# Two-layer cross-attention kernel, first FFN: weight absolute sums shared between the Vector and Scalar engines, w2 column sums moved into the first batch iteration

A Trainium2 kernel in raw Bass, reviewed for correctness before it was run.

## The reference

~~~python
import numpy as np
import jax
import jax.numpy as jnp
def _softmax(x, axis=-1):
    return jax.nn.softmax(x, axis=axis)
def _gelu(x):
    return jax.nn.gelu(x, approximate=True)
def _silu(x):
    return jax.nn.silu(x)
def _sigmoid(x):
    return jax.nn.sigmoid(x)
def _layernorm(x, axis=-1, eps=1e-05):
    m = jnp.mean(x, axis=axis, keepdims=True)
    v = jnp.var(x, axis=axis, keepdims=True)
    return (x - m) / jnp.sqrt(v + eps)
def _scatter_add(tgt, idx, src, axis=0):
    return tgt.at[idx].add(src)
def _segment_sum(src, seg, n):
    return jax.ops.segment_sum(src, seg, n)
kernel_name = 'mk_xattn_ffn_d2_seqx_r2_24097a'
def setup_inputs(seed: int=0):
    np.random.seed(seed)
    _w = jnp.asarray
    def _rec_inputs():
        import jax
        import jax.numpy as jnp
        _rk = jax.random.key(seed)
        x = 0.0003765 + 1 * jax.random.normal(jax.random.fold_in(_rk, 1), (8, 512, 512), jnp.float32)
        _lenS = 512 - jax.random.randint(jax.random.fold_in(_rk, 7), (8,), 0, max(1, 512 // 4) + 1, jnp.int32)
        _lenS2 = 77 - jax.random.randint(jax.random.fold_in(_rk, 8), (8,), 0, max(1, 77 // 4) + 1, jnp.int32)
        _ctx_1024P = jax.random.normal(jax.random.fold_in(_rk, 11), (8, 16, 512), jnp.float32)
        _ctx_1024c = jax.random.dirichlet(jax.random.fold_in(_rk, 511), 0.3 * jnp.ones((16,), jnp.float32), (8, 77))
        _ctx_1024t = jnp.einsum('bsk,bkd->bsd', _ctx_1024c, _ctx_1024P)
        _ctx_1024t = _ctx_1024t * jax.lax.rsqrt(jnp.mean(jnp.square(_ctx_1024t)) + 1e-12) * 0.953939
        ctx_1024 = -0.000292821 + 1.00034 * (_ctx_1024t + 0.3 * jax.random.normal(jax.random.fold_in(_rk, 611), (8, 77, 512), jnp.float32))
        _validS = jnp.arange(512)[None, :] < _lenS[:, None]
        _validS2 = jnp.arange(77)[None, :] < _lenS2[:, None]
        _causal = jnp.tril(jnp.ones((512, 512), dtype=bool))
        mask_Bx1xSxS2_ik1 = jnp.where(jnp.broadcast_to(_validS2[:, None, None, :], (8, 1, 512, 77)), 1, 0).astype(jnp.int32)
        return (x, ctx_1024, mask_Bx1xSxS2_ik1)
    x, ctx_1024, mask_Bx1xSxS2_ik1 = _rec_inputs()
    def _L0_xattn_setup():
        import jax, jax.numpy as jnp
        import numpy as np
        EMBED_DIM = 512
        HEADS = 16
        HEAD_DIM = EMBED_DIM // HEADS
        N, SEQ = (2, 1024)
        key = jax.random.key(seed)
        ks = jax.random.split(key, 9)
        s = 1.0 / np.sqrt(HEAD_DIM)
        inp = {'values': jax.random.normal(ks[0], (N, SEQ, EMBED_DIM), jnp.float32), 'keys': jax.random.normal(ks[1], (N, SEQ, EMBED_DIM), jnp.float32), 'query': jax.random.normal(ks[2], (N, SEQ, EMBED_DIM), jnp.float32), 'mask': jax.random.randint(ks[3], (N, 1, SEQ, SEQ), 0, 2, jnp.int32), 'Wv': jax.random.normal(ks[4], (HEAD_DIM, HEAD_DIM), jnp.float32) * s, 'Wk': jax.random.normal(ks[5], (HEAD_DIM, HEAD_DIM), jnp.float32) * s, 'Wq': jax.random.normal(ks[6], (HEAD_DIM, HEAD_DIM), jnp.float32) * s, 'Wo': jax.random.normal(ks[7], (EMBED_DIM, EMBED_DIM), jnp.float32) * (1.0 / np.sqrt(EMBED_DIM)), 'bo': jax.random.normal(ks[8], (EMBED_DIM,), jnp.float32) * 0.01}
        return inp
    _L0_xattn_all = _L0_xattn_setup()
    _L0_xattn_in = {k: v for k, v in _L0_xattn_all.items() if k in ('Wv', 'Wk', 'Wq', 'Wo', 'bo')}
    del _L0_xattn_all
    def _L0_ffn_setup():
        import jax, jax.numpy as jnp
        import numpy as np
        B, S, D_MODEL, D_HIDDEN = (4, 1024, 512, 2048)
        def act_quant(x):
            scale = 127.0 / jnp.clip(jnp.max(jnp.abs(x), axis=-1, keepdims=True), 1e-05)
            return jnp.clip(jnp.round(x * scale), -128, 127) / scale
        def weight_quant(w):
            scale = 1.0 / jnp.clip(jnp.mean(jnp.abs(w)), 1e-05)
            return jnp.clip(jnp.round(w * scale), -1, 1) / scale
        def bit_linear(x, w):
            xq = x + jax.lax.stop_gradient(act_quant(x) - x)
            wq = w + jax.lax.stop_gradient(weight_quant(w) - w)
            return jnp.einsum('bsd,hd->bsh', xq, wq)
        def depthwise_conv1d(x_bcl, w, b):
            y = jax.lax.conv_general_dilated(x_bcl, w, window_strides=(1,), padding=[(1, 1)], dimension_numbers=('NCH', 'OIH', 'NCH'), feature_group_count=x_bcl.shape[1])
            return y + b[None, :, None]
        key = jax.random.key(seed)
        ks = jax.random.split(key, 5)
        lim1 = 1.0 / np.sqrt(D_MODEL)
        lim2 = 1.0 / np.sqrt(D_HIDDEN)
        limc = 1.0 / np.sqrt(3.0)
        return {'x': jax.random.normal(ks[0], (B, S, D_MODEL), dtype=jnp.float32), 'w1': jax.random.uniform(ks[1], (D_HIDDEN, D_MODEL), jnp.float32, -lim1, lim1), 'conv_w': jax.random.uniform(ks[2], (D_HIDDEN, 1, 3), jnp.float32, -limc, limc), 'conv_b': jax.random.uniform(ks[3], (D_HIDDEN,), jnp.float32, -limc, limc), 'w2': jax.random.uniform(ks[4], (D_MODEL, D_HIDDEN), jnp.float32, -lim2, lim2)}
    _L0_ffn_all = _L0_ffn_setup()
    _L0_ffn_in = {k: v for k, v in _L0_ffn_all.items() if k in ('w1', 'conv_w', 'conv_b', 'w2')}
    del _L0_ffn_all
    def _L1_xattn_setup():
        import jax, jax.numpy as jnp
        import numpy as np
        B, S, D, H, DK = (4, 1024, 512, 16, 64)
        def _proj(x, W, b):
            y = jnp.einsum('bsd,ed->bse', x, W) + b
            return y.reshape(x.shape[0], x.shape[1], H, DK).transpose(0, 2, 1, 3)
        key = jax.random.key(seed)
        ks = jax.random.split(key, 10)
        scale = 1.0 / np.sqrt(D)
        return {'input_Q': jax.random.normal(ks[0], (B, S, D), jnp.float32), 'input_K': jax.random.normal(ks[1], (B, S, D), jnp.float32), 'input_V': jax.random.normal(ks[2], (B, S, D), jnp.float32), 'Wq': jax.random.normal(ks[3], (H * DK, D), jnp.float32) * scale, 'bq': jax.random.normal(ks[4], (H * DK,), jnp.float32) * scale, 'Wk': jax.random.normal(ks[5], (H * DK, D), jnp.float32) * scale, 'bk': jax.random.normal(ks[6], (H * DK,), jnp.float32) * scale, 'Wv': jax.random.normal(ks[7], (H * DK, D), jnp.float32) * scale, 'bv': jax.random.normal(ks[8], (H * DK,), jnp.float32) * scale, 'Wo': jax.random.normal(ks[9], (D, H * DK), jnp.float32) * scale}
    _L1_xattn_all = _L1_xattn_setup()
    _L1_xattn_in = {k: v for k, v in _L1_xattn_all.items() if k in ('Wq', 'bq', 'Wk', 'bk', 'Wv', 'bv', 'Wo')}
    del _L1_xattn_all
    def _L1_ffn_setup():
        import jax, jax.numpy as jnp
        import numpy as np
        NUM_EXPERTS = 8
        TOP_K = 2
        MOE_DIM = 1024
        def _moe_forward(x, moe_router, moe_w13, moe_w2):
            b, s, d = x.shape
            x_flat = x.reshape(b * s, d)
            router_logits = jnp.einsum('td,de->te', x_flat, moe_router)
            topk_logits, topk_idx = jax.lax.top_k(router_logits, TOP_K)
            topk_weights = jax.nn.softmax(topk_logits, axis=-1).astype(x.dtype)
            tokens = x_flat.shape[0]
            expert_ids = topk_idx.reshape(tokens * TOP_K)
            dispatch_weights = topk_weights.reshape(tokens * TOP_K)
            sort_idx = jnp.argsort(expert_ids, axis=0)
            token_ids = jnp.arange(tokens * TOP_K, dtype=jnp.int32) // TOP_K
            token_ids_sort = token_ids[sort_idx]
            x_sort = x_flat[token_ids_sort]
            w_sort = dispatch_weights[sort_idx].astype(x_flat.dtype)
            group_sizes = jnp.bincount(expert_ids, length=NUM_EXPERTS).astype(jnp.int32)
            w13_out = jax.lax.ragged_dot(x_sort, moe_w13, group_sizes)
            gate, up = jnp.split(w13_out, [MOE_DIM], axis=-1)
            hidden = jax.nn.silu(gate) * up
            out_dispatch = jax.lax.ragged_dot(hidden, moe_w2, group_sizes)
            out_flat = jnp.zeros_like(x_flat).at[token_ids_sort].add(out_dispatch * w_sort[:, None], mode='drop')
            return out_flat.reshape(b, s, d)
        key = jax.random.key(seed)
        k1, k2, k3, k4 = jax.random.split(key, 4)
        B, S, D = (4, 1024, 512)
        x = jax.random.normal(k1, (B, S, D), dtype=jnp.float32)
        moe_router = jax.random.normal(k2, (D, NUM_EXPERTS), dtype=jnp.float32) * 0.02
        moe_w13 = jax.random.normal(k3, (NUM_EXPERTS, D, 2 * MOE_DIM), dtype=jnp.float32) * 0.02
        moe_w2 = jax.random.normal(k4, (NUM_EXPERTS, MOE_DIM, D), dtype=jnp.float32) * 0.02
        return {'x': x, 'moe_router': moe_router, 'moe_w13': moe_w13, 'moe_w2': moe_w2}
    _L1_ffn_all = _L1_ffn_setup()
    _L1_ffn_in = {k: v for k, v in _L1_ffn_all.items() if k in ('moe_router', 'moe_w13', 'moe_w2')}
    del _L1_ffn_all
    return {'x': x, 'ctx_1024': ctx_1024, 'mask_Bx1xSxS2_ik1': mask_Bx1xSxS2_ik1, 'L0_xattn_Wv': _L0_xattn_in['Wv'], 'L0_xattn_Wk': _L0_xattn_in['Wk'], 'L0_xattn_Wq': _L0_xattn_in['Wq'], 'L0_xattn_Wo': _L0_xattn_in['Wo'], 'L0_xattn_bo': _L0_xattn_in['bo'], 'L0_ffn_w1': _L0_ffn_in['w1'], 'L0_ffn_conv_w': _L0_ffn_in['conv_w'], 'L0_ffn_conv_b': _L0_ffn_in['conv_b'], 'L0_ffn_w2': _L0_ffn_in['w2'], 'L1_xattn_Wq': _L1_xattn_in['Wq'], 'L1_xattn_bq': _L1_xattn_in['bq'], 'L1_xattn_Wk': _L1_xattn_in['Wk'], 'L1_xattn_bk': _L1_xattn_in['bk'], 'L1_xattn_Wv': _L1_xattn_in['Wv'], 'L1_xattn_bv': _L1_xattn_in['bv'], 'L1_xattn_Wo': _L1_xattn_in['Wo'], 'L1_ffn_moe_router': _L1_ffn_in['moe_router'], 'L1_ffn_moe_w13': _L1_ffn_in['moe_w13'], 'L1_ffn_moe_w2': _L1_ffn_in['moe_w2']}
def reference(x, ctx_1024, mask_Bx1xSxS2_ik1, L0_xattn_Wv, L0_xattn_Wk, L0_xattn_Wq, L0_xattn_Wo, L0_xattn_bo, L0_ffn_w1, L0_ffn_conv_w, L0_ffn_conv_b, L0_ffn_w2, L1_xattn_Wq, L1_xattn_bq, L1_xattn_Wk, L1_xattn_bk, L1_xattn_Wv, L1_xattn_bv, L1_xattn_Wo, L1_ffn_moe_router, L1_ffn_moe_w13, L1_ffn_moe_w2):
    import jax
    import jax.numpy as jnp
    def _L0_xattn_ref(values, keys, query, mask, Wv, Wk, Wq, Wo, bo):
        import jax, jax.numpy as jnp
        import numpy as np
        EMBED_DIM = 512
        HEADS = 16
        HEAD_DIM = EMBED_DIM // HEADS
        N, SEQ = (2, 1024)
        n, q_len = (query.shape[0], query.shape[1])
        v_len, k_len = (values.shape[1], keys.shape[1])
        v = values.reshape(n, v_len, HEADS, HEAD_DIM)
        k = keys.reshape(n, k_len, HEADS, HEAD_DIM)
        q = query.reshape(n, q_len, HEADS, HEAD_DIM)
        v = jnp.einsum('nlhd,ed->nlhe', v, Wv)
        k = jnp.einsum('nlhd,ed->nlhe', k, Wk)
        q = jnp.einsum('nlhd,ed->nlhe', q, Wq)
        energy = jnp.einsum('nqhd,nkhd->nhqk', q, k)
        energy = jnp.where(mask == 0, jnp.float32(-1e+20), energy)
        attention = jax.nn.softmax(energy / jnp.sqrt(jnp.float32(EMBED_DIM)), axis=3)
        out = jnp.einsum('nhql,nlhd->nqhd', attention, v).reshape(n, q_len, EMBED_DIM)
        out = out @ Wo.T + bo
        return out
    def _L0_ffn_ref(x, w1, conv_w, conv_b, w2):
        import jax, jax.numpy as jnp
        import numpy as np
        B, S, D_MODEL, D_HIDDEN = (4, 1024, 512, 2048)
        def act_quant(x):
            scale = 127.0 / jnp.clip(jnp.max(jnp.abs(x), axis=-1, keepdims=True), 1e-05)
            return jnp.clip(jnp.round(x * scale), -128, 127) / scale
        def weight_quant(w):
            scale = 1.0 / jnp.clip(jnp.mean(jnp.abs(w)), 1e-05)
            return jnp.clip(jnp.round(w * scale), -1, 1) / scale
        def bit_linear(x, w):
            xq = x + jax.lax.stop_gradient(act_quant(x) - x)
            wq = w + jax.lax.stop_gradient(weight_quant(w) - w)
            return jnp.einsum('bsd,hd->bsh', xq, wq)
        def depthwise_conv1d(x_bcl, w, b):
            y = jax.lax.conv_general_dilated(x_bcl, w, window_strides=(1,), padding=[(1, 1)], dimension_numbers=('NCH', 'OIH', 'NCH'), feature_group_count=x_bcl.shape[1])
            return y + b[None, :, None]
        h = bit_linear(x, w1)
        h = depthwise_conv1d(h.transpose(0, 2, 1), conv_w, conv_b)
        h = h.transpose(0, 2, 1)
        h = jax.nn.silu(h)
        return bit_linear(h, w2)
    def _L1_xattn_ref(input_Q, input_K, input_V, Wq, bq, Wk, bk, Wv, bv, Wo):
        import jax, jax.numpy as jnp
        import numpy as np
        B, S, D, H, DK = (4, 1024, 512, 16, 64)
        def _proj(x, W, b):
            y = jnp.einsum('bsd,ed->bse', x, W) + b
            return y.reshape(x.shape[0], x.shape[1], H, DK).transpose(0, 2, 1, 3)
        Q = _proj(input_Q, Wq, bq)
        K = _proj(input_K, Wk, bk)
        V = _proj(input_V, Wv, bv)
        scores = jnp.einsum('bhqd,bhkd->bhqk', Q, K) / np.sqrt(DK).astype(np.float32)
        attn = jax.nn.softmax(scores, axis=-1)
        context = jnp.einsum('bhqk,bhkd->bhqd', attn, V)
        context = context.transpose(0, 2, 1, 3).reshape(input_Q.shape[0], -1, H * DK)
        return jnp.einsum('bse,de->bsd', context, Wo)
    def _L1_ffn_ref(x, moe_router, moe_w13, moe_w2):
        import jax, jax.numpy as jnp
        import numpy as np
        NUM_EXPERTS = 8
        TOP_K = 2
        MOE_DIM = 1024
        def _moe_forward(x, moe_router, moe_w13, moe_w2):
            b, s, d = x.shape
            x_flat = x.reshape(b * s, d)
            router_logits = jnp.einsum('td,de->te', x_flat, moe_router)
            topk_logits, topk_idx = jax.lax.top_k(router_logits, TOP_K)
            topk_weights = jax.nn.softmax(topk_logits, axis=-1).astype(x.dtype)
            tokens = x_flat.shape[0]
            expert_ids = topk_idx.reshape(tokens * TOP_K)
            dispatch_weights = topk_weights.reshape(tokens * TOP_K)
            sort_idx = jnp.argsort(expert_ids, axis=0)
            token_ids = jnp.arange(tokens * TOP_K, dtype=jnp.int32) // TOP_K
            token_ids_sort = token_ids[sort_idx]
            x_sort = x_flat[token_ids_sort]
            w_sort = dispatch_weights[sort_idx].astype(x_flat.dtype)
            group_sizes = jnp.bincount(expert_ids, length=NUM_EXPERTS).astype(jnp.int32)
            w13_out = jax.lax.ragged_dot(x_sort, moe_w13, group_sizes)
            gate, up = jnp.split(w13_out, [MOE_DIM], axis=-1)
            hidden = jax.nn.silu(gate) * up
            out_dispatch = jax.lax.ragged_dot(hidden, moe_w2, group_sizes)
            out_flat = jnp.zeros_like(x_flat).at[token_ids_sort].add(out_dispatch * w_sort[:, None], mode='drop')
            return out_flat.reshape(b, s, d)
        return _moe_forward(x, moe_router, moe_w13, moe_w2)
    x = x + _L0_xattn_ref(ctx_1024, ctx_1024, _layernorm(x, axis=-1), mask_Bx1xSxS2_ik1, L0_xattn_Wv, L0_xattn_Wk, L0_xattn_Wq, L0_xattn_Wo, L0_xattn_bo)
    x = x + _L0_ffn_ref(_layernorm(x, axis=-1), L0_ffn_w1, L0_ffn_conv_w, L0_ffn_conv_b, L0_ffn_w2)
    x = x + _L1_xattn_ref(_layernorm(x, axis=-1), ctx_1024, ctx_1024, L1_xattn_Wq, L1_xattn_bq, L1_xattn_Wk, L1_xattn_bk, L1_xattn_Wv, L1_xattn_bv, L1_xattn_Wo)
    x = x + _L1_ffn_ref(_layernorm(x, axis=-1), L1_ffn_moe_router, L1_ffn_moe_w13, L1_ffn_moe_w2)
    return x
_drawn_inputs = setup_inputs
def setup_inputs(seed=0):
    import zlib
    import numpy as np
    out = dict(_drawn_inputs(seed))
    spreads = {}
    factors = {'L0_xattn_bo': 7.418, 'L1_xattn_bq': 5.244, 'L1_xattn_bk': 8.0}
    for name, (base, spread) in spreads.items():
        noise = np.random.default_rng([zlib.crc32(name.encode()), seed]).standard_normal(out[name].shape)
        drawn = base * np.exp(spread * noise) if base else spread * noise
        out[name] = jnp.asarray(drawn.astype(out[name].dtype))
    for name, factor in factors.items():
        out[name] = (out[name] * factor).astype(out[name].dtype)
    return out
~~~

## The kernel before

This version passed the check below.

Parts that the change does not touch are left out, as marked.

~~~python
from contextlib import ExitStack
import numpy as np
import concourse.bass as bass
from concourse import mybir
F32 = mybir.dt.float32
BF16 = mybir.dt.bfloat16
F16 = mybir.dt.float16
I32 = mybir.dt.int32
U32 = mybir.dt.uint32
ALU = mybir.AluOpType
ACT = mybir.ActivationFunctionType
AX = mybir.AxisListType
P = 128
B, S, D = 8, 512, 512
KEYS = 77
H = 16
TPS = S // P
NT = B * TPS
KD = D // P
BK = B * KEYS
HALF = H // 2
EPS = 1e-5
MAGIC = 12582912.0
MASKED = -1e20
OFFSET = 1536.0
WHOLE = 2.0 ** 23 + 0x6600
class Chain:
    def __init__(self, engine, sem, base=0):
        self.engine, self.sem, self.base, self.n = engine, sem, base, 0
    def __call__(self, instruction):
        self.n += 1
        instruction.then_inc(self.sem, 1)
        self.engine.wait_ge(self.sem, self.base + self.n)
def at_least(engine, sem, value):
    if not (isinstance(value, int) and value <= 0):
        engine.wait_ge(sem, value)
class Signals:
# ... lines 38 to 41 left out
    def __call__(self, name):
        self.taken.append(self.nc.alloc_semaphore(name=self.prefix + name))
# ... lines 44 to 48 left out
class Core:
    def __init__(self, nc, stack):
        sb = lambda name, shape, dt: stack.enter_context(nc.sbuf_tensor(name, shape, dt))
# ... lines 52 to 57 left out
        self.ident_bf = sb("ident_bf", [P, P], BF16)
def row_stats(nc, core, stats, rows, chain, t):
    chain(nc.vector.bn_stats(stats[:, :], rows))
    chain(nc.vector.tensor_copy(core.stats[:, t, :], stats[:, :]))
def norm_on_dve(nc, dve, core, chain, variance_ready, root_ready):
    var, root, work, mean, gap = (core.norm_tmp[:, i, :] for i in range(5))
    st = core.stats
# ... lines 65 to 78 left out
NORM_STEPS = 8
# ... lines 80 to 82 left out
def context(nc, core, x_in, w, bv_row, keys0, values0, keys1_out, values1_out):
    QUARTERS = 4
    per = NT // QUARTERS
    DH = 32
    CH = {0: D // P, 1: 2 * D // P}
    BANKS = 8
    FULL_BLOCKS, REST = divmod(BK, P)
    BLOCKS = FULL_BLOCKS + 1
    with ExitStack() as stack:
        sb = lambda name, shape, dt=F32: stack.enter_context(nc.sbuf_tensor("c_" + name, shape, dt))
        sem = stack.enter_context(Signals(nc, "c_"))
        bank = [stack.enter_context(nc.psum_tensor(f"c_bank{i}", [P, 512], F32)) for i in range(BANKS)]
# ... lines 95 to 168 left out
        def _(pe):
            pe.wait_ge(small_in, 16 * 5)
            nc.tensor.matmul(bank[BANKS - 1][:, 0:DH], wk4[:, :, :].rearrange("e j d -> e (j d)"), wq[:, :],
                             start=True, stop=True).then_inc(wkq_ready, 1)
            pe.wait_ge(wkq_placed, 4)
            pe.wait_ge(ctx_in, 32)
# ... lines 175 to 243 left out
def attention0(nc, core, keys, values, w):
    CH = 4
    ROWS_OF = 4
    DH = P // ROWS_OF
    SCALE = float(1.0 / np.sqrt(np.float32(D)))
    QUARTER = CH * KEYS
    with ExitStack() as stack:
        sb = lambda name, shape, dt=F32: stack.enter_context(nc.sbuf_tensor("a0_" + name, shape, dt))
        pb = lambda name, shape, dt=F32: stack.enter_context(nc.psum_tensor("a0_" + name, shape, dt))
        sem = lambda name: stack.enter_context(nc.semaphore("a0_" + name))
# ... lines 254 to 291 left out
        def _(sp):
# ... lines 293 to 295 left out
            target, source, arrived = w["ahead"]
            sp.dma_start(target, source).then_inc(arrived, 16)
        @block.gpsimd
        def _(pool):
# ... lines 300 to 376 left out
        def _(act):
            norm_on_act(nc, act, core, variance_ready, root_ready)
            act.wait_ge(steps, NORM_STEPS)
            def norm(t):
                if t >= 2:
# ... lines 382 to 403 left out
            def mixed(t):
# ... lines 405 to 408 left out
                nc.scalar.activation(mixed_t[:, t % 2, :, :], bank(u)[:, :].rearrange("p (c n) -> p c n", c=CH),
                                     ACT.Copy).then_inc(unit_copied, 1)
            norm(0)
            norm(1)
# ... lines 413 to 428 left out
        def _(dve):
# ... lines 430 to 433 left out
            def shift(t, half):
# ... lines 435 to 443 left out
                dve.wait_ge(biased, 2 * t + half + 1)
                nc.vector.tensor_reduce(top[:, half, :], heads(now), AX.X, ALU.max).then_inc(topped, 1)
                dve.wait_ge(topped, 2 * t + half + 1)
                nc.vector.tensor_tensor(heads(now), heads(now), top[:, half, :].unsqueeze(2).broadcast_to(
                    [P, HALF, KEYS]), ALU.subtract).then_inc(shifted, 1)
            def invert(t, half):
                sums = total[:, t % 2, half, :]
                dve.wait_ge(exp_done, 2 * t + half + 1)
                if t >= 2:
                    dve.wait_ge(probs_ready, 2 * (t - 2) + half + 1)
                nc.vector.tensor_reduce(sums, heads(e[:, t % 2, half, :]), AX.X, ALU.add).then_inc(summed, 1)
                dve.wait_ge(summed, 2 * t + half + 1)
                nc.vector.reciprocal(sums, sums).then_inc(inverted, 1)
            def add(t):
                dve.wait_ge(bo_added, t + 1)
# ... lines 459 to 476 left out
def attention1(nc, core, plan, w):
    CH = 8
    HPC = H // CH
    DH = P // HPC
    QUARTERS = 4
    PER = H // QUARTERS
    SCALE = float(1.0 / np.sqrt(np.float32(DH)))
    WIDTH = PER * KEYS
    E = EXPERTS
    SENT = 4
    LATE = NT - 2 * TPS
    GROUPS = [tuple(range(t, t + TPS)) for t in range(0, LATE, TPS)] + [(t, t + 1) for t in range(LATE, NT, 2)]
    EARLY = 6
    SPLIT_AT = NT - TPS
    SPREAD = 32
    with ExitStack() as stack:
        sb = lambda name, shape, dt=F32: stack.enter_context(nc.sbuf_tensor("a1_" + name, shape, dt))
        pb = lambda name, shape, dt=F32: stack.enter_context(nc.psum_tensor("a1_" + name, shape, dt))
        sem = lambda name: stack.enter_context(nc.semaphore("a1_" + name))
# ... lines 496 to 591 left out
        STEPS = NT + 6
        TAIL = NT + 3
# ... lines 594 to 596 left out
        unit, copied, low, turned_at = {}, {}, {}, {}
        def place(key, by_act=True, by_dve=True):
            unit[key] = len(unit)
            if by_act:
# ... lines 601 to 639 left out
        def _(sp):
# ... lines 641 to 656 left out
            for n in range(PER13):
                if n == EARLY:
                    sp.wait_ge(unit_ready, unit["mix", NT - 1, 1] + 1)
                if n >= 2:
                    sp.wait_ge(chunk_low, n - 1)
                sp.dma_start(raw_chunk(n), weight_rows(w["w13"], w["w2"], 0, n)).then_inc(chunk_in[n % 2], 16)
            for i in range(SENT):
                sp.wait_ge(sent_out[i], 32 * LATE // SENT)
# ... lines 665 to 668 left out
        def _(pool):
# ... lines 670 to 674 left out
            pool.wait_ge(ones_made, 1)
            nc.gpsimd.tensor_copy(ones[:, :], ones_f[:, :]).then_inc(constants, 1)
            pool.wait_ge(constants, 4)
            nc.gpsimd.affine_select(out=ones_f[:, :], in_=ones_f[:, :], compare_op=ALU.is_gt, fill=0.0, base=0,
# ... lines 679 to 731 left out
        def _(pe):
# ... lines 733 to 757 left out
            def logits_of(t):
                u = unit["logits", t]
                if t == 0:
                    pe.wait_ge(sums_made, 1)
                pe.wait_ge(unit_copied, copied[unit["part", t]])
                ring_free(u)
# ... lines 764 to 872 left out
        def _(act):
            norm_on_act(nc, act, core, variance_ready, root_ready)
            act.wait_ge(steps, NORM_STEPS)
            at_turn = {n: key for key, n in turned_at.items()}
            def norm(key):
# ... lines 878 to 888 left out
            def route_turned(t):
# ... lines 890 to 893 left out
                nc.scalar.activation(row_t[:, :, t % 2, :], bank(u)[:, :].rearrange("p (k n) -> p k n", k=KD),
                                     ACT.Copy).then_inc(unit_copied, 1)
            def turned(t):
                b, i = divmod(t, TPS)
# ... lines 898 to 920 left out
            def split_high(n):
                act.wait_ge(chunk_in[n % 2], 16 * (n // 2 + 1))
                nc.scalar.activation(weight_parts(plan, 0, n)[0], raw_chunk(n), ACT.Copy).then_inc(chunk_high, 1)
            def exponential(t, half):
                act.wait_ge(shifted, 2 * t + half + 1)
# ... lines 926 to 949 left out
            for k in range(KD):
                nc.scalar.activation(wq[:, 0, k, :], raw_q[:, k, :], ACT.Copy).then_inc(weights_high, 1)
            for t in range(2, TPS):
                turned(t)
# ... lines 954 to 1003 left out
            act.wait_ge(gap_made, 1)
            nc.scalar.activation(plan.weights[:, 1, :], gap[:, :], ACT.Exp).then_inc(ratio_made, 1)
            act.wait_ge(ratio_made, 1)
        @block.vector
        def _(dve):
# ... lines 1009 to 1028 left out
            def shift(t, half):
                raw = scores[half][:, :, 0:WIDTH].rearrange("p g (h k) -> p g h k", h=PER)
                tops = top[:, half, :].rearrange("p (g h) -> p g h", g=2)
                dve.wait_ge(scores_ready, 2 * t + half + 1)
                nc.vector.tensor_reduce(tops, raw, AX.X, ALU.max).then_inc(topped, 1)
                dve.wait_ge(topped, 2 * t + half + 1)
                if t >= 2:
# ... lines 1036 to 1039 left out
            def invert(t, half):
                sums = total[:, t % 2, half, :]
                dve.wait_ge(exp_done, 2 * t + half + 1)
                if t >= 2:
                    dve.wait_ge(probs_ready, 2 * (t - 2) + half + 1)
                nc.vector.tensor_reduce(sums, heads(e[:, t % 2, half, :]), AX.X, ALU.add).then_inc(summed, 1)
                dve.wait_ge(summed, 2 * t + half + 1)
                nc.vector.reciprocal(sums, sums).then_inc(inverted, 1)
            def add(t):
                dve.wait_ge(out_ready, t + 1)
# ... lines 1050 to 1065 left out
            def norms(g):
# ... lines 1067 to 1074 left out
                routed(nc.vector.tensor_tensor(rstd, rstd, work, ALU.mult))
                nc.vector.tensor_tensor(core.shift[:, tiles], mean, rstd, ALU.mult).then_inc(norms_made, 1)
            def logits_copy(t):
                u = unit["logits", t]
# ... lines 1079 to 1166 left out
            routed(nc.vector.tensor_reduce(sums[:, :], core.ident[:, :].rearrange("p (j m) -> p m j", m=SPREAD)[:, 0:E, :],
                                           AX.X, ALU.add))
            nc.vector.tensor_copy(sums[:, :], sums[:, :]).then_inc(sums_made, 1)
            dve.wait_ge(constants, 3)
            routed(nc.vector.tensor_copy(order[:, :], order_i[:, :]))
# ... lines 1172 to 1202 left out
def ffn(nc, core, w, hidden, w1_in):
    HID = 4 * D
    HC = HID // P
    BUF = 4
    GROUPS = ((0, 5), (5, 10), (10, 14), (14, HC))
    FULL = 127.0
    SMALLEST = 1e-5
# ... lines 1210 to 1212 left out
    with ExitStack() as stack:
        sb = lambda name, shape, dt=F32: stack.enter_context(nc.sbuf_tensor("f_" + name, shape, dt))
        pb = lambda name, shape, dt=F32: stack.enter_context(nc.psum_tensor("f_" + name, shape, dt))
        sem = stack.enter_context(Signals(nc, "f_"))
        w1 = sb("w1", [P, KD, HID], BF16)
        w2 = sb("w2", [P, HC, D], F16)
        shared = sb("shared", [P, HC * D])
        quarter = HC * D // 4
        hq = low_halves(hidden[:, :, :])
        y = shared[:, 2 * quarter:3 * quarter].rearrange("p (c n) -> p c n", c=BUF)
        side = shared[:, 3 * quarter:].rearrange("p (c n) -> p c n", c=BUF)
        raw = (hidden[:, :, :].rearrange("p c n -> p (c n)"), shared[:, :])
        sums = sb("sums", [P, 2])
        mean = sb("mean", [P, 2])
        inv_mean = sb("inv_mean", [P, 2])
        ones = sb("ones", [P, P])
        whole = sb("whole", [P, 1])
        back = sb("back", [P, 1])
        ident_16 = sb("ident_16", [P, P], F16)
        ones_16 = sb("ones_16", [P, P], F16)
        minus = sb("minus", [P, P], F16)
        w2_sums = sb("w2_sums", [P, D], F16)
        conv_w = sb("conv_w", [P, HC, 3])
        conv_b = sb("conv_b", [P, HC])
        xn = sb("xn", [P, TPS, D])
# ... lines 1238 to 1243 left out
        padded = sb("padded", [P, BUF, S + 2])
        tops = sb("tops", [P, 2, S])
        top2 = sb("top2", [P, TPS])
        up2 = sb("up2", [P, TPS])
        down2 = sb("down2", [P, TPS])
        up2_row = sb("up2_row", [P, S])
        zero_row = sb("zero_row", [P, 2 * D], BF16)
        product = [pb(f"product{i}", [P, 512]) for i in range(2)]
        out = [pb(f"out{i}", [P, 512]) for i in range(TPS)]
        front = pb("front", [P, 2, 512], F16)
        scales_bank = pb("scales_bank", [P, 512])
        w2_in = sem("w2_in"); small_in = sem("small_in"); zeroed = sem("zeroed")
        sums_made = sem("sums_made"); sums_ready = sem("sums_ready"); weights_made = sem("weights_made")
        variance_ready = sem("variance_ready"); root_ready = sem("root_ready")
        xn_made = sem("xn_made"); up_made = sem("up_made"); wide_made = sem("wide_made")
        rounding = sem("rounding")
        columns_ready = sem("columns_ready"); columns_copied = sem("columns_copied")
        front_ready = sem("front_ready"); front_copied = sem("front_copied")
        row_ready = sem("row_ready"); row_copied = sem("row_copied")
        product_ready = sem("product_ready"); scaled_down = sem("scaled_down")
        taps_made = sem("taps_made"); left_added = sem("left_added"); right_added = sem("right_added")
        hidden_made = sem("hidden_made")
        tops_made = sem("tops_made"); tops_flipped = sem("tops_flipped"); wide2_made = sem("wide2_made")
        row2_ready = sem("row2_ready"); row2_copied = sem("row2_copied")
        scaled_up = sem("scaled_up"); rounded = sem("rounded")
        hq_used = sem("hq_used"); out_added = sem("out_added")
        row_zeroed = sem("row_zeroed")
        steps = sem("steps"); norm_steps = sem("norm_steps")
        group_steps = sem("group_steps"); top_steps = sem("top_steps"); stats_made = sem("stats_made")
        block = stack.enter_context(nc.Block("ffn"))
        def iterations(engine, iteration):
            iteration(0, 0, True, False, True)
            iteration(1, 1, True, True, True)
            with engine.Fori(1, B // 2 - 1) as half:
                iteration(2 * half, 0, True, True, True)
                iteration(2 * half + 1, 1, True, True, True)
            iteration(B - 2, 0, True, True, True)
            iteration(B - 1, 1, True, True, False)
            iteration(B, 0, False, True, False)
        @block.sync
        def _(sp):
            sp.dma_start(raw[1].rearrange("p (k n) -> p k n", k=HC), w["w2_t"].rearrange("(k p) n -> p k n", p=P)
                         ).then_inc(w2_in, 16)
            sp.dma_start(conv_w[:, :, :], w["conv_w"]).then_inc(small_in, 16)
            sp.dma_start(conv_b[:, :], w["conv_b"]).then_inc(small_in, 16)
            sp.wait_ge(row_zeroed, 1)
            blocks = ROWS // P // FILLS
            for f in range(FILLS):
                sp.wait_ge(left_added, HC * f + 1)
                part = w["sorted_x"][f * blocks * P:(f + 1) * blocks * P, :]
                sp.dma_start(part.rearrange("(s p) d -> p s d", p=P),
                             zero_row[:, :].unsqueeze(1).broadcast_to([P, blocks, 2 * D])).then_inc(w["cleared"], 16)
            sp.dma_start(w["sorted_y"].rearrange("(s p) d -> p s d", p=P),
                         zero_row[:, :].bitcast(F32).unsqueeze(1).broadcast_to([P, SLOTS, D])).then_inc(w["cleared"], 16)
        @block.gpsimd
        def _(pool):
            nc.gpsimd.memset(ones[:, :], 1.0).then_inc(zeroed, 1)
            nc.gpsimd.memset(whole[:, :], WHOLE).then_inc(zeroed, 1)
            nc.gpsimd.memset(back[:, :], -OFFSET).then_inc(zeroed, 1)
            nc.gpsimd.tensor_copy(ident_16[:, :], core.ident[:, :]).then_inc(zeroed, 1)
            nc.gpsimd.memset(ones_16[:, :], 1.0).then_inc(zeroed, 1)
            nc.gpsimd.memset(minus[:, :], -OFFSET / P).then_inc(zeroed, 1)
            nc.gpsimd.memset(padded[:, :, 0:1], 0.0).then_inc(zeroed, 1)
            nc.gpsimd.memset(padded[:, :, S + 1:S + 2], 0.0).then_inc(zeroed, 1)
            nc.gpsimd.memset(zero_row[:, :], 0.0).then_inc(row_zeroed, 1)
            def iteration(b, parity, has_middle, has_back, has_front):
                def scale_up(j):
                    if has_back and j < HC:
                        nc.gpsimd.tensor_tensor(hidden[:, j, :], hidden[:, j, :], up2_row[:, :], ALU.mult
                                                ).then_inc(scaled_up, 1)
                if has_back:
                    pool.wait_ge(row2_copied, b)
                scale_up(0)
                scale_up(1)
                for j in range(HC):
                    scale_up(j + 2)
                    if has_middle:
                        pool.wait_ge(left_added, HC * b + j + 1)
                        nc.gpsimd.tensor_tensor(y[:, j % BUF, :], y[:, j % BUF, :], side[:, j % BUF, :], ALU.add
                                                ).then_inc(right_added, 1)
            iterations(pool, iteration)
        @block.tensor
        def _(pe):
            def weight_sums(i):
                pe.wait_ge(sums_made, i + 1)
                nc.tensor.matmul(scales_bank[:, 0:1], ones[:, :], sums[:, i:i + 1], start=True, stop=True
                                 ).then_inc(sums_ready, 1)
            def flip(n, pair):
                pe.wait_ge(rounding, TPS * n + 2 * pair + 2)
                at_least(pe, front_copied, TPS // 2 * n + pair)
                for i in range(2):
                    for k in range(KD):
                        last = nc.tensor.transpose(front[:, i, k * P:(k + 1) * P],
                                                   xq[:, 2 * pair + i, k * P:(k + 1) * P], ident_16[:, :])
                last.then_inc(front_ready, 1)
            def scales_row(n):
                pe.wait_ge(wide_made, n + 1)
                at_least(pe, row2_copied, n - 1)
                for i in range(TPS):
                    last = nc.tensor.matmul(scales_bank[:, i * P:(i + 1) * P], wide[:, i, :], core.ident[:, :],
                                            start=True, stop=True)
                last.then_inc(row_ready, 1)
            pe.wait_ge(zeroed, 6)
            weight_sums(0)
            pe.wait_ge(weights_made, 1)
            scales_row(0)
            for pair in range(TPS // 2):
                flip(0, pair)
            pe.wait_ge(row_copied, 1)
            weight_sums(1)
            pe.wait_ge(weights_made, 2)
            for j in range(HC):
                last = nc.tensor.matmul(out[0][:, :], ones_16[:, :], w2[:, j, :], start=(j == 0), stop=(j == HC - 1))
            last.then_inc(columns_ready, 1)
            pe.wait_ge(front_copied, TPS // 2)
            def first(b, j, parity):
                at_least(pe, scaled_down, HC * b + j - 1)
                for k in range(KD):
                    last = nc.tensor.matmul(product[j % 2][:, :], w1[:, k, j % HC * P:(j % HC + 1) * P],
                                            xq_t[:, parity, k, :], start=(k == 0), stop=(k == KD - 1))
                last.then_inc(product_ready, 1)
            first(0, 0, 0)
            first(0, 1, 0)
            def iteration(b, parity, has_middle, has_back, has_front):
                done = b - 1
                def second(j):
                    if not has_back or j < 0:
                        return
                    if j == 0:
                        pe.wait_ge(columns_copied, 1)
                        at_least(pe, out_added, TPS * done)
                        for i in range(TPS):
                            nc.tensor.matmul(out[i][:, :], minus[:, :], w2_sums[:, :], start=True, stop=False)
                    pe.wait_ge(rounded, HC * done + j + 1)
                    for i in range(TPS):
                        last = nc.tensor.matmul(out[i][:, :], hq[:, j, i * P:(i + 1) * P], w2[:, j, :],
                                                start=False, stop=(j == HC - 1))
                    last.then_inc(hq_used, 1)
                LAG = 1
                for j in range(HC + LAG):
                    if has_middle and j + 2 < HC:
                        first(b, j + 2, parity)
                    elif has_front and HC <= j + 2 < HC + 2:
                        if j + 2 == HC:
                            pe.wait_ge(front_copied, TPS // 2 * (b + 2))
                        first(b, j + 2, 1 - parity)
                    if has_front and j == 7:
                        scales_row(b + 1)
                    if has_front and j in (8, 11):
                        flip(b + 1, j // 11)
                    second(j - LAG)
                if has_middle:
                    pe.wait_ge(tops_made, b + 1)
                    at_least(pe, row_copied, b + 1 + has_front)
                    for i in range(TPS):
                        last = nc.tensor.transpose(scales_bank[:, i * P:(i + 1) * P], tops[:, 0, i * P:(i + 1) * P],
                                                   core.ident[:, :])
                    last.then_inc(tops_flipped, 1)
                    pe.wait_ge(wide2_made, b + 1)
                    for i in range(TPS):
                        last = nc.tensor.matmul(scales_bank[:, i * P:(i + 1) * P], wide[:, i, :],
                                                core.ident[:, :], start=True, stop=True)
                    last.then_inc(row2_ready, 1)
            iterations(pe, iteration)
        @block.scalar
        def _(act):
            norm_on_act(nc, act, core, variance_ready, root_ready)
            def normed(n, i):
                t = TPS * n + i
                at_least(act, front_ready, TPS // 2 * n)
                nc.scalar.activation(xn[:, i, :], core.x[:, t, :], ACT.Identity, bias=column(core.shift, t),
                                     scale=column(core.rstd, t)).then_inc(xn_made, 1)
# ... lines 1416 to 1419 left out
            def copy_row(n, parity):
                act.wait_ge(row_ready, n + 1)
                at_least(act, scaled_down, HC * (n - 1))
                nc.scalar.activation(down_row[:, parity, :], scales_bank[:, :], ACT.Copy, scale=mean[:, 0:1]
                                     ).then_inc(row_copied, 1)
            def copy_front(n, pair, parity):
                at_least(act, product_ready, HC * (n - 1))
                act.wait_ge(front_ready, TPS // 2 * n + pair + 1)
                for i in range(2):
                    t = 2 * pair + i
                    last = nc.scalar.activation(xq_t[:, parity, :, t * P:(t + 1) * P],
                                                front[:, i, :].rearrange("p (k n) -> p k n", k=KD), ACT.Identity,
                                                bias=back[:, :])
                last.then_inc(front_copied, 1)
            act.wait_ge(zeroed, 3)
            act.wait_ge(steps, NORM_STEPS)
            for i in range(TPS):
                normed(0, i)
            for i in range(TPS):
                to_whole(0, i)
            copy_row(0, 0)
            for pair in range(TPS // 2):
                copy_front(0, pair, 0)
            act.wait_ge(small_in, 32)
            act.wait_ge(columns_ready, 1)
            nc.scalar.activation(w2_sums[:, :], out[0][:, :], ACT.Copy).then_inc(columns_copied, 1)
            def taps(b, j):
                act.wait_ge(scaled_down, HC * b + j + 1)
                at_least(act, hidden_made, HC * b + j + 1 - BUF)
                nc.scalar.activation(y[:, j % BUF, :], padded[:, j % BUF, 1:S + 1], ACT.Identity,
                                     bias=column(conv_b, j % HC), scale=conv_w[:, j % HC, 1:2])
                nc.scalar.activation(side[:, j % BUF, :], padded[:, j % BUF, 2:S + 2], ACT.Copy,
                                     scale=conv_w[:, j % HC, 2:3]).then_inc(taps_made, 1)
            taps(0, 0)
            def iteration(b, parity, has_middle, has_back, has_front):
                done = b - 1
                def silu(j):
                    act.wait_ge(right_added, HC * b + j + 1)
                    if has_back:
                        act.wait_ge(hq_used, HC * done + j + 1)
                    nc.scalar.activation(hidden[:, j, :], y[:, j % BUF, :], ACT.Silu).then_inc(hidden_made, 1)
                def round_up(j):
                    if has_back:
                        act.wait_ge(scaled_up, HC * done + j + 1)
                        nc.scalar.activation(hidden[:, j, :], hidden[:, j, :], ACT.Identity, bias=whole[:, :]
                                             ).then_inc(rounded, 1)
                if not has_middle:
                    for j in range(HC):
                        round_up(j)
# ... lines 1469 to 1475 left out
                        if has_front:
                            if j in (0, 1):
                                normed(b + 1, 2 * j)
                                normed(b + 1, 2 * j + 1)
                            elif j in (4, 5):
                                to_whole(b + 1, 2 * j - 8)
                                to_whole(b + 1, 2 * j - 7)
                            elif j == 8:
                                copy_row(b + 1, 1 - parity)
                            elif j in (9, 12):
                                copy_front(b + 1, j // 12, 1 - parity)
                    silu(HC - 1)
                if has_middle:
                    act.wait_ge(row2_ready, b + 1)
                    at_least(act, scaled_up, HC * b)
                    nc.scalar.activation(up2_row[:, :], scales_bank[:, :], ACT.Copy).then_inc(row2_copied, 1)
            iterations(act, iteration)
        @block.vector
        def _(dve):
            norm_on_dve(nc, dve, core, Chain(dve, steps), variance_ready, root_ready)
            chain = Chain(dve, steps, NORM_STEPS)
            def ternary(i, arrived, weights):
                flat = weights[:, :, :].rearrange("p c n -> p (c n)")
                dve.wait_ge(arrived, 16)
                nc.vector.tensor_reduce(sums[:, i:i + 1], raw[i], AX.X, ALU.add, apply_absolute_value=True
                                        ).then_inc(sums_made, 1)
                dve.wait_ge(sums_ready, i + 1)
                chain(nc.vector.tensor_scalar(mean[:, i:i + 1], scales_bank[:, 0:1], 1.0 / (D * HID), SMALLEST,
                                              ALU.mult, ALU.max))
                chain(nc.vector.reciprocal(inv_mean[:, i:i + 1], mean[:, i:i + 1]))
                chain(nc.vector.tensor_scalar(raw[i], raw[i], inv_mean[:, i:i + 1], MAGIC, ALU.mult, ALU.add))
                chain(nc.vector.tensor_scalar(raw[i], raw[i], MAGIC, 1.0, ALU.subtract, ALU.min))
                nc.vector.tensor_scalar(flat, raw[i], -1.0, None, ALU.max).then_inc(weights_made, 1)
            def scales(n):
                norm = Chain(dve, norm_steps, 3 * n)
                dve.wait_ge(xn_made, TPS * (n + 1))
                at_least(dve, wide_made, n)
                at_least(dve, rounding, TPS * n)
                norm(nc.vector.tensor_reduce(top[:, :], xn[:, :, :], AX.X, ALU.max, apply_absolute_value=True))
                norm(nc.vector.tensor_scalar(top[:, :], top[:, :], SMALLEST, None, ALU.max))
                norm(nc.vector.reciprocal(up[:, :], top[:, :]))
                nc.vector.tensor_scalar(up[:, :], up[:, :], FULL, None, ALU.mult).then_inc(up_made, 1)
                at_least(dve, row2_ready, n - 1)
                nc.vector.tensor_scalar(wide[:, :, :], top[:, :].unsqueeze(2).broadcast_to([P, TPS, P]),
                                        1.0 / FULL, None, ALU.mult).then_inc(wide_made, 1)
            ternary(0, w1_in, w1)
            scales(0)
            ternary(1, w2_in, w2)
            dve.wait_ge(zeroed, 8)
            def scale_down(b, j, parity):
                dve.wait_ge(product_ready, HC * b + j + 1)
                at_least(dve, taps_made, HC * b + j + 1 - BUF)
                at_least(dve, left_added, HC * b + j + 1 - BUF)
                nc.vector.tensor_tensor(padded[:, j % BUF, 1:S + 1], product[j % 2][:, :], down_row[:, parity, :],
                                        ALU.mult).then_inc(scaled_down, 1)
            dve.wait_ge(row_copied, 1)
            scale_down(0, 0, 0)
            scale_down(0, 1, 0)
            def iteration(b, parity, has_middle, has_back, has_front):
                done = b - 1
                def largest(g):
# ... lines 1537 to 1539 left out
                    dve.wait_ge(hidden_made, HC * b + hi)
                    result = chain if g < len(GROUPS) - 1 else (lambda last: last.then_inc(tops_made, 1))
                    chain(nc.vector.tensor_reduce(tops[:, min(g, 1), :],
                                                  hidden[:, lo:hi, :].rearrange("p c n -> p n c"), AX.X, ALU.max,
# ... lines 1544 to 1546 left out
                for j in range(HC):
                    if has_middle and j + 2 < HC:
                        scale_down(b, j + 2, parity)
                    elif has_front:
                        if j + 2 == HC:
                            dve.wait_ge(row_copied, b + 2)
                        scale_down(b, j + 2, 1 - parity)
                    if has_middle:
# ... lines 1555 to 1595 left out
PRODUCTS = ((0, 0), (0, 1), (1, 0))
EXPERTS = 8
MID = 1024
MC = MID // P
CW = 1024
CHUNKS = (KD * 2 * MID + MC * D) // CW
PER13 = KD * 2 * MID // CW
SLOTS = (2 * B * S) // P + EXPERTS - 1
REGION = B * S
FILLS = 8
ROWS = EXPERTS * REGION + 1024
class Plan:
    def __init__(self, nc, stack):
        sb = lambda name, shape, dt: stack.enter_context(nc.sbuf_tensor(name, shape, dt))
# ... lines 1610 to 1615 left out
        self.x_in = [stack.enter_context(nc.semaphore(f"x_in{i}")) for i in range(2)]
# ... lines 1617 to 1622 left out
        self.lower_in = stack.enter_context(nc.semaphore("lower_in"))
# ... lines 1624 to 1629 left out
        self.jump = sb("plan_jump", [P, EXPERTS], F32)
def weight_rows(w13, w2, x, c):
    if c < PER13:
        k, col = divmod(c * CW, 2 * MID)
# ... lines 1634 to 1644 left out
EARLY_ADDS = 16
def experts(nc, core, plan, w, sorted_x, sorted_y, results):
    with ExitStack() as stack:
        sb = lambda name, shape, dt=F32: stack.enter_context(nc.sbuf_tensor("e_" + name, shape, dt))
        pb = lambda name, shape, dt=F32: stack.enter_context(nc.psum_tensor("e_" + name, shape, dt))
        sem = lambda name: stack.enter_context(nc.semaphore("e_" + name))
# ... lines 1651 to 1681 left out
        LOWER = len(plan.lower)
# ... lines 1683 to 1686 left out
        PAIRS = SLOTS // 2
# ... lines 1688 to 1697 left out
        def _(pool):
# ... lines 1699 to 1708 left out
            def load(n):
                raw = plan.raw[:, n % 2, :]
                if later[n][1] >= PER13:
                    raw = raw.rearrange("p (k n) -> p k n", n=D)
                pool.dma_start(raw, weight_rows(w["w13"], w["w2"], *later[n])).then_inc(raw_in[n % 2], 16)
            load(0)
            load(1)
            for n, (x, c) in enumerate(later):
# ... lines 1717 to 1723 left out
                pool.wait_ge(raw_in[n % 2], 16 * (n // 2 + 1))
                nc.gpsimd.tensor_copy(parts[0], plan.raw[:, n % 2, :]).then_inc(split, 1)
                pool.wait_ge(split, 2 * n + 1)
                nc.gpsimd.tensor_tensor(parts[1], plan.raw[:, n % 2, :], parts[0], ALU.subtract
# ... lines 1728 to 1839 left out
        def _(act):
# ... lines 1841 to 1844 left out
            def out_copy(s, u, last):
# ... lines 1846 to 1848 left out
                if not last:
                    act.wait_ge(mid_low, 2 * s + 4)
                nc.scalar.activation(y_rows[:, u, :], out[:, :], ACT.Copy).then_inc(out_copied, 1)
            def slot(s, u, first, last):
                gates(s, 0)
# ... lines 1854 to 1927 left out
def program(nc, t):
    with ExitStack() as stack:
        core = Core(nc, stack)
        scratch = lambda name, shape, dt=F32: nc.dram_tensor(name, shape, dt).ap()
# ... lines 1932 to 1935 left out
        cleared = stack.enter_context(nc.semaphore("cleared"))
        with ExitStack() as both:
            hidden = both.enter_context(nc.sbuf_tensor("hidden", [P, 4 * KD, S], F32))
            w1_in = both.enter_context(nc.semaphore("w1_in"))
            ahead = (hidden[:, :, :].rearrange("p c n -> p (c n)").rearrange("p (k n) -> p k n", k=KD),
                     t["w1_t"].rearrange("(k p) n -> p k n", p=P), w1_in)
            with ExitStack() as first:
                keys0 = first.enter_context(nc.sbuf_tensor("keys0", [P, KD, BK], F32))
                values0 = first.enter_context(nc.sbuf_tensor("values0", [KEYS, B, D], F32))
# ... lines 1945 to 1972 left out
def kernel(**inputs):
# ... lines 1974 to 1977 left out
    tensors = {name: nc.dram_tensor("in_" + name, a.shape, mybir.dt.from_np(a.dtype), kind="ExternalInput").ap()
               for name, a in arrays.items()}
    tensors["out"] = nc.dram_tensor("out", [B * S, D], F32, kind="ExternalOutput").ap()
# ... lines 1981 to 1984 left out
~~~

## The change

The start of the ternary FFN is shortened by taking work off the Vector engine. Half of the absolute sum of w1 and all of that of w2 now run on the Scalar engine as `ACT.Abs` with `accum_out`, and the discarded elementwise result goes into the still empty weight tiles viewed as fp32. TensorE adds the two halves in PSUM. The w2 total gets `out[1]` so that it need not wait for `scales_bank`, and the w2 column sums are interleaved with the first batch's products, where `out[0]` is idle.

~~~diff
--- before.py
+++ after.py
@@ -1221,9 +1221,9 @@
         hq = low_halves(hidden[:, :, :])
         y = shared[:, 2 * quarter:3 * quarter].rearrange("p (c n) -> p c n", c=BUF)
         side = shared[:, 3 * quarter:].rearrange("p (c n) -> p c n", c=BUF)
         raw = (hidden[:, :, :].rearrange("p c n -> p (c n)"), shared[:, :])
-        sums = sb("sums", [P, 2])
+        sums = sb("sums", [P, 2, 2])
         mean = sb("mean", [P, 2])
         inv_mean = sb("inv_mean", [P, 2])
         ones = sb("ones", [P, P])
         whole = sb("whole", [P, 1])
@@ -1252,9 +1252,9 @@
         out = [pb(f"out{i}", [P, 512]) for i in range(TPS)]
         front = pb("front", [P, 2, 512], F16)
         scales_bank = pb("scales_bank", [P, 512])
         w2_in = sem("w2_in"); small_in = sem("small_in"); zeroed = sem("zeroed")
-        sums_made = sem("sums_made"); sums_ready = sem("sums_ready"); weights_made = sem("weights_made")
+        first_summed = sem("first_summed"); half_summed = sem("half_summed"); sums_ready = sem("sums_ready"); weights_made = sem("weights_made")
         variance_ready = sem("variance_ready"); root_ready = sem("root_ready")
         xn_made = sem("xn_made"); up_made = sem("up_made"); wide_made = sem("wide_made")
         rounding = sem("rounding")
         columns_ready = sem("columns_ready"); columns_copied = sem("columns_copied")
@@ -1296,8 +1296,9 @@
             sp.dma_start(w["sorted_y"].rearrange("(s p) d -> p s d", p=P),
                          zero_row[:, :].bitcast(F32).unsqueeze(1).broadcast_to([P, SLOTS, D])).then_inc(w["cleared"], 16)
         @block.gpsimd
         def _(pool):
+            pool.wait_ge(steps, NORM_STEPS)
             nc.gpsimd.memset(ones[:, :], 1.0).then_inc(zeroed, 1)
             nc.gpsimd.memset(whole[:, :], WHOLE).then_inc(zeroed, 1)
             nc.gpsimd.memset(back[:, :], -OFFSET).then_inc(zeroed, 1)
             nc.gpsimd.tensor_copy(ident_16[:, :], core.ident[:, :]).then_inc(zeroed, 1)
@@ -1324,10 +1325,14 @@
             iterations(pool, iteration)
         @block.tensor
         def _(pe):
             def weight_sums(i):
-                pe.wait_ge(sums_made, i + 1)
-                nc.tensor.matmul(scales_bank[:, 0:1], ones[:, :], sums[:, i:i + 1], start=True, stop=True
+                pe.wait_ge(half_summed, 2 * i + 1)
+                if i == 0:
+                    pe.wait_ge(first_summed, 1)
+                bank = (scales_bank, out[1])[i]
+                nc.tensor.matmul(bank[:, 0:1], ones[:, :], sums[:, i, 0:1], start=True, stop=False)
+                nc.tensor.matmul(bank[:, 0:1], ones[:, :], sums[:, i, 1:2], start=False, stop=True
                                  ).then_inc(sums_ready, 1)
             def flip(n, pair):
                 pe.wait_ge(rounding, TPS * n + 2 * pair + 2)
                 at_least(pe, front_copied, TPS // 2 * n + pair)
@@ -1345,17 +1350,12 @@
                 last.then_inc(row_ready, 1)
             pe.wait_ge(zeroed, 6)
             weight_sums(0)
             pe.wait_ge(weights_made, 1)
+            weight_sums(1)
             scales_row(0)
             for pair in range(TPS // 2):
                 flip(0, pair)
-            pe.wait_ge(row_copied, 1)
-            weight_sums(1)
-            pe.wait_ge(weights_made, 2)
-            for j in range(HC):
-                last = nc.tensor.matmul(out[0][:, :], ones_16[:, :], w2[:, j, :], start=(j == 0), stop=(j == HC - 1))
-            last.then_inc(columns_ready, 1)
             pe.wait_ge(front_copied, TPS // 2)
             def first(b, j, parity):
                 at_least(pe, scaled_down, HC * b + j - 1)
                 for k in range(KD):
@@ -1391,8 +1391,14 @@
                         scales_row(b + 1)
                     if has_front and j in (8, 11):
                         flip(b + 1, j // 11)
                     second(j - LAG)
+                    if not has_back and j < HC:
+                        pe.wait_ge(weights_made, 2)
+                        column_sums = nc.tensor.matmul(out[0][:, :], ones_16[:, :], w2[:, j, :], start=(j == 0),
+                                                       stop=(j == HC - 1))
+                        if j == HC - 1:
+                            column_sums.then_inc(columns_ready, 1)
                 if has_middle:
                     pe.wait_ge(tops_made, b + 1)
                     at_least(pe, row_copied, b + 1 + has_front)
                     for i in range(TPS):
@@ -1430,20 +1436,28 @@
                     last = nc.scalar.activation(xq_t[:, parity, :, t * P:(t + 1) * P],
                                                 front[:, i, :].rearrange("p (k n) -> p k n", k=KD), ACT.Identity,
                                                 bias=back[:, :])
                 last.then_inc(front_copied, 1)
+            def sum_half(i, half, arrived, weights):
+                n = HC * D // 2
+                act.wait_ge(arrived, 16)
+                at_least(act, half_summed, 2 * i + half - 1)
+                nc.scalar.activation(weights[:, :, :].rearrange("p c n -> p (c n)").bitcast(F32),
+                                     raw[i][:, half * n:(half + 1) * n], ACT.Abs,
+                                     accum_out=sums[:, i, half:half + 1]).then_inc(half_summed, 1)
+            sum_half(0, 1, w1_in, w1)
             act.wait_ge(zeroed, 3)
             act.wait_ge(steps, NORM_STEPS)
             for i in range(TPS):
                 normed(0, i)
+            for half in range(2):
+                sum_half(1, half, w2_in, w2)
             for i in range(TPS):
                 to_whole(0, i)
             copy_row(0, 0)
             for pair in range(TPS // 2):
                 copy_front(0, pair, 0)
             act.wait_ge(small_in, 32)
-            act.wait_ge(columns_ready, 1)
-            nc.scalar.activation(w2_sums[:, :], out[0][:, :], ACT.Copy).then_inc(columns_copied, 1)
             def taps(b, j):
                 act.wait_ge(scaled_down, HC * b + j + 1)
                 at_least(act, hidden_made, HC * b + j + 1 - BUF)
                 nc.scalar.activation(y[:, j % BUF, :], padded[:, j % BUF, 1:S + 1], ACT.Identity,
@@ -1484,8 +1498,11 @@
                                 copy_row(b + 1, 1 - parity)
                             elif j in (9, 12):
                                 copy_front(b + 1, j // 12, 1 - parity)
                     silu(HC - 1)
+                if not has_back:
+                    act.wait_ge(columns_ready, 1)
+                    nc.scalar.activation(w2_sums[:, :], out[0][:, :], ACT.Copy).then_inc(columns_copied, 1)
                 if has_middle:
                     act.wait_ge(row2_ready, b + 1)
                     at_least(act, scaled_up, HC * b)
                     nc.scalar.activation(up2_row[:, :], scales_bank[:, :], ACT.Copy).then_inc(row2_copied, 1)
@@ -1496,12 +1513,14 @@
             chain = Chain(dve, steps, NORM_STEPS)
             def ternary(i, arrived, weights):
                 flat = weights[:, :, :].rearrange("p c n -> p (c n)")
                 dve.wait_ge(arrived, 16)
-                nc.vector.tensor_reduce(sums[:, i:i + 1], raw[i], AX.X, ALU.add, apply_absolute_value=True
-                                        ).then_inc(sums_made, 1)
+                if i == 0:
+                    nc.vector.tensor_reduce(sums[:, 0, 0:1], raw[0][:, 0:HC * D // 2], AX.X, ALU.add,
+                                            apply_absolute_value=True).then_inc(first_summed, 1)
                 dve.wait_ge(sums_ready, i + 1)
-                chain(nc.vector.tensor_scalar(mean[:, i:i + 1], scales_bank[:, 0:1], 1.0 / (D * HID), SMALLEST,
+                bank = (scales_bank, out[1])[i]
+                chain(nc.vector.tensor_scalar(mean[:, i:i + 1], bank[:, 0:1], 1.0 / (D * HID), SMALLEST,
                                               ALU.mult, ALU.max))
                 chain(nc.vector.reciprocal(inv_mean[:, i:i + 1], mean[:, i:i + 1]))
                 chain(nc.vector.tensor_scalar(raw[i], raw[i], inv_mean[:, i:i + 1], MAGIC, ALU.mult, ALU.add))
                 chain(nc.vector.tensor_scalar(raw[i], raw[i], MAGIC, 1.0, ALU.subtract, ALU.min))
~~~

## The check

The check is the build for the chip, then a run in the instruction-level simulator with its race detector on. The run must end, and the outputs must be finite and agree with the reference within bounds. The ways it can end:

A. it passes
B. a data race: two accesses to the same memory (SBUF, PSUM or DRAM) that nothing orders, a PSUM bank conflict among them
C. a semaphore race: a wait that different increments can meet, or an increment or clear that is not ordered with a wait and can change what the wait sees
D. deadlock or hang: instructions wait on each other for ever, whether the build finds the cycle, the simulator stops, or the run times out
E. NaN or inf turns up in an output or on the way
F. wrong values: finite, but they differ from the reference by more than the check allows
G. a read of memory that was never written or still holds another tile's data, or an access out of bounds
H. the build refuses the kernel: no space, an operand or instruction that the hardware rules do not allow, or a check of the builder such as low-precision accumulation
I. the chip stops the program with an error

## The review, before the run

**Sums.** DVE writes `sums[:, 0, 0:1]` and ACT writes the other three columns.
- PE waits on `half_summed` at `2 * i + 1`, and on `first_summed` for i = 0.
- ACT increments `half_summed` three times: w1 half 1, then w2 halves 0 and 1. The waits for 1 and 3 therefore match.
- `sums_ready` rises once per `weight_sums`, on the second matmul, and DVE waits for 1 and 2.

**Discarded fp32 output in w1 and w2.** Each tile holds 8192 two-byte elements, which is 4096 fp32, and `n = HC * D // 2` is 4096, so the write fits.
- DVE overwrites `flat` only after `sums_ready`, which follows the ACT increments through PE.
- The two ACT writes into w2 are separated by the wait for `half_summed` 2.
- `flat` covers every element before PE reads the weights, because `weights_made` 1 or 2 precedes each read.

**raw[0] and raw[1].** ACT waits for `w1_in` and `w2_in` itself. DVE's in-place scaling starts only after `sums_ready`, so no half is altered while it is being summed.

**Lost wait: `columns_ready` before `taps(0, 0)`.** `y` and `side` lie in `shared`, which ternary(1) still reads in its last instruction. `taps` waits for `scaled_down` 1, and `scale_down(0, 0)` follows that instruction on DVE. A later compute instruction's increment covers earlier compute instructions on the same engine. The passing version already relies on this, since the write of `y` has no increment and the following write of `side` carries `taps_made`.

**Lost wait: `row_copied` 1 on PE.** It kept `scales_bank` intact until `copy_row(0, 0)` had read it.
- The next write is `scales_row(1)` at j = 7, and its own `at_least(pe, row2_copied, n - 1)` is zero there.
- PE has by then passed `pe.wait_ge(front_copied, TPS // 2)`. Those increments come from ACT instructions after `copy_row(0, 0)`, so the read is over.
- `wide` is still protected by DVE's wait for `row_copied` 1.

**Banks.**
- `out[1]` is read by DVE before `weights_made` 2. PE has waited for that long before `second(0)` at b = 1.
- `out[0]` holds one accumulation group over sixteen j, and nothing else writes that bank in iteration 0. The interleaved groups use `product`, `front` and `scales_bank`. The Trainium skill's "PSUM — Partial Sum Buffer" confines a start's clearing to its own bank.
- ACT copies `out[0]` after `columns_ready`, and the b = 1 write waits for `columns_copied`.

**Deadlock.**
- Pool now waits for `steps` 8. DVE and ACT reach that without Pool, and ACT already uses the same wait.
- `weight_sums(1)` needs `half_summed` 3, which ACT gives before `to_whole`. ACT's earlier waits are `variance_ready`, `zeroed`, `steps`, its own earlier `half_summed` and the DMAs.
- The column-sum wait for `weights_made` 2 needs only `sums_ready` 2, already sent.
- ACT waits for `columns_ready` after `silu(HC - 1)`. PE reaches j = 15 with `scaled_down` 16 and `front_copied` 4, both produced earlier in that iteration.
- Only b = 0 has `has_back` false, so the added code runs once, outside the `Fori`.

**Shapes and space.** `sums` grows by 8 bytes per partition and there is one more semaphore. `bitcast(F32)` on a contiguous bf16 view has a precedent in `zero_row`. The number of `chain` steps is unchanged.

**Numerics.** The order of the fp32 summation changes. Per partition the error is about 1e-6 and much smaller after 128 partitions are combined. With a million weights, at most a stray one near 0.5 rounds the other way. The effect on routing is tiny.

**Least trusted place.** `accum_out` on `ACT.Abs` has no other visible use. It must start from zero, write one fp32 per partition, and be covered by the attached increment. After that come the two waits now carried only by engine order.

A 87%, B 4%, C 1%, D 2%, E 1%, F 2%, G 1%, H 2%, I 0%.

Forecast: A

## The result

The version passed the check. It also gave the right result on a Trainium2 chip.

## Why

The new sums hold because each reader waits for counts that only the needed writers can produce. DVE fills `sums[:, 0, 0:1]` and raises `first_summed`. ACT fills the other three columns and raises `half_summed` to 1, 2 and 3 in that order. PE waits for `2 * i + 1`, which is 1 and 3, plus `first_summed` when i is 0. Had PE waited for `i + 1` as the old code did, the second total could have read `sums[:, 1, 1:2]` before ACT wrote it (not run).

The discarded `ACT.Abs` results are safe in the weight tiles. Each holds 8192 two-byte elements per partition, and the 4096 fp32 results fill exactly that space. DVE writes the real weights only after `dve.wait_ge(sums_ready, i + 1)`, behind PE's wait on the ACT counts. The same wait keeps DVE's in-place scaling of `raw[i]` away from ACT's reads. The two ACT writes into the w2 tile are ordered by `at_least(act, half_summed, 2 * i + half - 1)`.

The second total needed its own bank or another wait. In the new order `weight_sums(1)` comes before `scales_row(0)` on PE, while DVE reads the total only in `ternary(1)`, after `scales(0)`. `scales_row(0)` waits only for `wide_made`, so in `scales_bank` it could have overwritten column 0 before that read (not run). `bank = (scales_bank, out[1])[i]`, used on both engines, removes the clash. The next write of `out[1]` is `second(0)` at b = 1, after PE passed `pe.wait_ge(weights_made, 2)`, which follows DVE's read.

The deleted `pe.wait_ge(row_copied, 1)` is covered twice. `pe.wait_ge(front_copied, TPS // 2)` is met by ACT instructions issued after `copy_row(0, 0)`. `first(0, 2)` also waits for `scaled_down` 1, which DVE raises after its own wait for `row_copied` 1. Both come before `scales_row(1)` at j = 7.

The deleted ACT wait for `columns_ready` had also kept `taps(0, 0)` from writing `y` and `side` while `ternary(1)` was still using `shared`. Now `act.wait_ge(scaled_down, HC * b + j + 1)` does so: `scale_down(0, 0)` follows `ternary(1)` on DVE. Issuing the first `scale_down` before `ternary(1)` would have broken this (not run).

The moved column sums form one group in `out[0]` over sixteen trips of j. The guard `not has_back` is true only for b = 0, since every other call of `iteration` passes `True` there. ACT copies the result after `columns_ready`, and `pe.wait_ge(columns_copied, 1)` stands before the first write of that bank at b = 1.

No cycle arises. On PE the last column-sum matmul, at j = 15, stands before the wait for `tops_made`. On ACT the wait for `columns_ready` stands after `silu(HC - 1)`, so every ACT instruction that DVE needs for `tops_made` is already issued. Pool's new wait for `steps` needs only DVE and ACT work that precedes any use of Pool's constants.

The passing result settles that `accum_out` with `ACT.Abs` gives a usable sum for both weights. It does not show how near any weight or routing decision lies to a flip, nor whether Pool's new wait was needed. The speed was not shown.

## On a chip

The version gave the right result on a Trainium2 chip, but such a run does not sample every timing. What stays open is an order now carried by one engine's instruction order plus a later increment: DVE's last use of `shared` before `scaled_down`. ACT's read of `scales_bank` before `front_copied` is of the same kind, but that read is also covered by its own increment of `row_copied`, through DVE's wait and `scaled_down`. This rests on the code and on the Trainium skill's "VectorE: DVE Perf Modes", which warns that consecutive instructions on that engine do not by themselves make a read after a write safe; the case of `shared` is a read before another engine's write, and the semaphore towards that engine sits on a later instruction.

## The review in hindsight

The forecast was right. The deciding step was to treat each removed wait as possibly doing several jobs and to look for what now does each of them: `front_copied` for the read of `scales_bank`, and `scaled_down` for the use of `shared` by `ternary(1)`. Counting `half_summed` as three increments against waits for 1 and 3 closed the likeliest semaphore slip.

Two things could have been stronger. The review checked that `out[1]` is free but did not say why the w2 total could no longer stay in `scales_bank`. For the lost `row_copied` wait it gave the path through `front_copied` only. The wait for `scaled_down` in `first(0, 2)` is a second path, and it does not depend on ACT's internal order. Naming `accum_out` as the least trusted place was fair, since no other use of it is printed.

## What to carry to other kernels

When a change removes or moves a wait, list every buffer that the wait protected, including views of the same storage, and find the remaining wait that covers each one. When a partial sum is split between engines, give each part its own column and count the increments for each reader. When work is reordered on TensorE, check whether a bank that was safe in the old order is now overwritten before its reader runs. The Trainium skill's "PSUM — Partial Sum Buffer" says that a fault between accumulation groups shows up as wrong numbers and not as an error, so for a group spread over a loop check that no other group starts in the same bank and quadrants while it is open.
